# Retuned schedule of a raw-Bass DLRM tower: when field chunks are brought in relative to the interaction steps, and how thickly the previous trip's MLP matmuls are interleaved

A Trainium2 kernel in raw Bass, reviewed for correctness before it was run.

## The reference

~~~python
import numpy as np
import jax
import jax.numpy as jnp
def _softmax(x, axis=-1):
    return jax.nn.softmax(x, axis=axis)
def _gelu(x):
    return jax.nn.gelu(x, approximate=True)
def _silu(x):
    return jax.nn.silu(x)
def _sigmoid(x):
    return jax.nn.sigmoid(x)
def _layernorm(x, axis=-1, eps=1e-05):
    m = jnp.mean(x, axis=axis, keepdims=True)
    v = jnp.var(x, axis=axis, keepdims=True)
    return (x - m) / jnp.sqrt(v + eps)
def _scatter_add(tgt, idx, src, axis=0):
    return tgt.at[idx].add(src)
def _segment_sum(src, seg, n):
    return jax.ops.segment_sum(src, seg, n)
kernel_name = 'mk_dlrm_tower_d1_rec_r8_b8f143'
def setup_inputs(seed: int=0):
    np.random.seed(seed)
    _w = jnp.asarray
    def _rec_inputs():
        import jax
        import jax.numpy as jnp
        _tk = jax.random.key(seed)
        dense_ctx = jax.random.normal(jax.random.fold_in(_tk, 190), (2048, 16), jnp.float32)
        ids = jnp.stack([jax.random.randint(jax.random.fold_in(_tk, 200 + f), (2048,), 0, v, jnp.int32) for f, v in enumerate([1000, 125000, 12500, 12500, 1000, 1250, 1000, 1000, 12500, 1000, 1000, 1000, 1250, 125000, 1000, 1000, 125000, 1250, 125000, 1250, 1250, 125000, 125000, 12500, 1000, 12500, 1000, 125000, 1250, 1000, 1000, 1000, 1250, 1000, 1250, 1250, 1250, 1000, 12500])], axis=1)
        tbl_0 = 0.05 * jax.random.normal(jax.random.fold_in(_tk, 500 + 0), (1000, 32), jnp.float32)
        tbl_1 = 0.05 * jax.random.normal(jax.random.fold_in(_tk, 500 + 1), (125000, 32), jnp.float32)
        tbl_2 = 0.05 * jax.random.normal(jax.random.fold_in(_tk, 500 + 2), (12500, 32), jnp.float32)
        tbl_3 = 0.05 * jax.random.normal(jax.random.fold_in(_tk, 500 + 3), (12500, 32), jnp.float32)
        tbl_4 = 0.05 * jax.random.normal(jax.random.fold_in(_tk, 500 + 4), (1000, 32), jnp.float32)
        tbl_5 = 0.05 * jax.random.normal(jax.random.fold_in(_tk, 500 + 5), (1250, 32), jnp.float32)
        tbl_6 = 0.05 * jax.random.normal(jax.random.fold_in(_tk, 500 + 6), (1000, 32), jnp.float32)
        tbl_7 = 0.05 * jax.random.normal(jax.random.fold_in(_tk, 500 + 7), (1000, 32), jnp.float32)
        tbl_8 = 0.05 * jax.random.normal(jax.random.fold_in(_tk, 500 + 8), (12500, 32), jnp.float32)
        tbl_9 = 0.05 * jax.random.normal(jax.random.fold_in(_tk, 500 + 9), (1000, 32), jnp.float32)
        tbl_10 = 0.05 * jax.random.normal(jax.random.fold_in(_tk, 500 + 10), (1000, 32), jnp.float32)
        tbl_11 = 0.05 * jax.random.normal(jax.random.fold_in(_tk, 500 + 11), (1000, 32), jnp.float32)
        tbl_12 = 0.05 * jax.random.normal(jax.random.fold_in(_tk, 500 + 12), (1250, 32), jnp.float32)
        tbl_13 = 0.05 * jax.random.normal(jax.random.fold_in(_tk, 500 + 13), (125000, 32), jnp.float32)
        tbl_14 = 0.05 * jax.random.normal(jax.random.fold_in(_tk, 500 + 14), (1000, 32), jnp.float32)
        tbl_15 = 0.05 * jax.random.normal(jax.random.fold_in(_tk, 500 + 15), (1000, 32), jnp.float32)
        tbl_16 = 0.05 * jax.random.normal(jax.random.fold_in(_tk, 500 + 16), (125000, 32), jnp.float32)
        tbl_17 = 0.05 * jax.random.normal(jax.random.fold_in(_tk, 500 + 17), (1250, 32), jnp.float32)
        tbl_18 = 0.05 * jax.random.normal(jax.random.fold_in(_tk, 500 + 18), (125000, 32), jnp.float32)
        tbl_19 = 0.05 * jax.random.normal(jax.random.fold_in(_tk, 500 + 19), (1250, 32), jnp.float32)
        tbl_20 = 0.05 * jax.random.normal(jax.random.fold_in(_tk, 500 + 20), (1250, 32), jnp.float32)
        tbl_21 = 0.05 * jax.random.normal(jax.random.fold_in(_tk, 500 + 21), (125000, 32), jnp.float32)
        tbl_22 = 0.05 * jax.random.normal(jax.random.fold_in(_tk, 500 + 22), (125000, 32), jnp.float32)
        tbl_23 = 0.05 * jax.random.normal(jax.random.fold_in(_tk, 500 + 23), (12500, 32), jnp.float32)
        tbl_24 = 0.05 * jax.random.normal(jax.random.fold_in(_tk, 500 + 24), (1000, 32), jnp.float32)
        tbl_25 = 0.05 * jax.random.normal(jax.random.fold_in(_tk, 500 + 25), (12500, 32), jnp.float32)
        tbl_26 = 0.05 * jax.random.normal(jax.random.fold_in(_tk, 500 + 26), (1000, 32), jnp.float32)
        tbl_27 = 0.05 * jax.random.normal(jax.random.fold_in(_tk, 500 + 27), (125000, 32), jnp.float32)
        tbl_28 = 0.05 * jax.random.normal(jax.random.fold_in(_tk, 500 + 28), (1250, 32), jnp.float32)
        tbl_29 = 0.05 * jax.random.normal(jax.random.fold_in(_tk, 500 + 29), (1000, 32), jnp.float32)
        tbl_30 = 0.05 * jax.random.normal(jax.random.fold_in(_tk, 500 + 30), (1000, 32), jnp.float32)
        tbl_31 = 0.05 * jax.random.normal(jax.random.fold_in(_tk, 500 + 31), (1000, 32), jnp.float32)
        tbl_32 = 0.05 * jax.random.normal(jax.random.fold_in(_tk, 500 + 32), (1250, 32), jnp.float32)
        tbl_33 = 0.05 * jax.random.normal(jax.random.fold_in(_tk, 500 + 33), (1000, 32), jnp.float32)
        tbl_34 = 0.05 * jax.random.normal(jax.random.fold_in(_tk, 500 + 34), (1250, 32), jnp.float32)
        tbl_35 = 0.05 * jax.random.normal(jax.random.fold_in(_tk, 500 + 35), (1250, 32), jnp.float32)
        tbl_36 = 0.05 * jax.random.normal(jax.random.fold_in(_tk, 500 + 36), (1250, 32), jnp.float32)
        tbl_37 = 0.05 * jax.random.normal(jax.random.fold_in(_tk, 500 + 37), (1000, 32), jnp.float32)
        tbl_38 = 0.05 * jax.random.normal(jax.random.fold_in(_tk, 500 + 38), (12500, 32), jnp.float32)
        _rk = jax.random.fold_in(_tk, 7)
        W_top1 = 0.0363456 * jax.random.normal(jax.random.fold_in(_tk, 801), (757, 512), jnp.float32)
        W_top2 = 0.0441942 * jax.random.normal(jax.random.fold_in(_tk, 802), (512, 256), jnp.float32)
        W_top3 = 0.0625 * jax.random.normal(jax.random.fold_in(_tk, 803), (256, 1), jnp.float32)
        b_top1 = jnp.zeros((512,), jnp.float32)
        b_top2 = jnp.zeros((256,), jnp.float32)
        return (dense_ctx, ids, tbl_0, tbl_1, tbl_2, tbl_3, tbl_4, tbl_5, tbl_6, tbl_7, tbl_8, tbl_9, tbl_10, tbl_11, tbl_12, tbl_13, tbl_14, tbl_15, tbl_16, tbl_17, tbl_18, tbl_19, tbl_20, tbl_21, tbl_22, tbl_23, tbl_24, tbl_25, tbl_26, tbl_27, tbl_28, tbl_29, tbl_30, tbl_31, tbl_32, tbl_33, tbl_34, tbl_35, tbl_36, tbl_37, tbl_38, W_top1, b_top1, W_top2, b_top2, W_top3)
    dense_ctx, ids, tbl_0, tbl_1, tbl_2, tbl_3, tbl_4, tbl_5, tbl_6, tbl_7, tbl_8, tbl_9, tbl_10, tbl_11, tbl_12, tbl_13, tbl_14, tbl_15, tbl_16, tbl_17, tbl_18, tbl_19, tbl_20, tbl_21, tbl_22, tbl_23, tbl_24, tbl_25, tbl_26, tbl_27, tbl_28, tbl_29, tbl_30, tbl_31, tbl_32, tbl_33, tbl_34, tbl_35, tbl_36, tbl_37, tbl_38, W_top1, b_top1, W_top2, b_top2, W_top3 = _rec_inputs()
    def _L0_rec_setup():
        import jax, jax.numpy as jnp
        import numpy as np
        F = 39
        def _pair_indices(f):
            row, col = ([], [])
            for i in range(f - 1):
                for j in range(i + 1, f):
                    row.append(i)
                    col.append(j)
            return (np.array(row, np.int32), np.array(col, np.int32))
        ROW, COL = _pair_indices(F)
        key = jax.random.key(seed)
        k1, k2 = jax.random.split(key)
        B, k = (1024, 32)
        P = F * (F - 1) // 2
        inputs = jax.random.normal(k1, (B, F, k), dtype=jnp.float32)
        w = jax.random.normal(k2, (k, P, k), dtype=jnp.float32)
        return {'inputs': inputs, 'w': w}
    _L0_rec_all = _L0_rec_setup()
    _L0_rec_in = {k: v for k, v in _L0_rec_all.items() if k in ('w',)}
    del _L0_rec_all
    return {'dense_ctx': dense_ctx, 'ids': ids, 'tbl_0': tbl_0, 'tbl_1': tbl_1, 'tbl_2': tbl_2, 'tbl_3': tbl_3, 'tbl_4': tbl_4, 'tbl_5': tbl_5, 'tbl_6': tbl_6, 'tbl_7': tbl_7, 'tbl_8': tbl_8, 'tbl_9': tbl_9, 'tbl_10': tbl_10, 'tbl_11': tbl_11, 'tbl_12': tbl_12, 'tbl_13': tbl_13, 'tbl_14': tbl_14, 'tbl_15': tbl_15, 'tbl_16': tbl_16, 'tbl_17': tbl_17, 'tbl_18': tbl_18, 'tbl_19': tbl_19, 'tbl_20': tbl_20, 'tbl_21': tbl_21, 'tbl_22': tbl_22, 'tbl_23': tbl_23, 'tbl_24': tbl_24, 'tbl_25': tbl_25, 'tbl_26': tbl_26, 'tbl_27': tbl_27, 'tbl_28': tbl_28, 'tbl_29': tbl_29, 'tbl_30': tbl_30, 'tbl_31': tbl_31, 'tbl_32': tbl_32, 'tbl_33': tbl_33, 'tbl_34': tbl_34, 'tbl_35': tbl_35, 'tbl_36': tbl_36, 'tbl_37': tbl_37, 'tbl_38': tbl_38, 'W_top1': W_top1, 'b_top1': b_top1, 'W_top2': W_top2, 'b_top2': b_top2, 'W_top3': W_top3, 'L0_rec_w': _L0_rec_in['w']}
def reference(dense_ctx, ids, tbl_0, tbl_1, tbl_2, tbl_3, tbl_4, tbl_5, tbl_6, tbl_7, tbl_8, tbl_9, tbl_10, tbl_11, tbl_12, tbl_13, tbl_14, tbl_15, tbl_16, tbl_17, tbl_18, tbl_19, tbl_20, tbl_21, tbl_22, tbl_23, tbl_24, tbl_25, tbl_26, tbl_27, tbl_28, tbl_29, tbl_30, tbl_31, tbl_32, tbl_33, tbl_34, tbl_35, tbl_36, tbl_37, tbl_38, W_top1, b_top1, W_top2, b_top2, W_top3, L0_rec_w):
    import jax
    import jax.numpy as jnp
    def _L0_rec_ref(inputs, w):
        import jax, jax.numpy as jnp
        import numpy as np
        F = 39
        def _pair_indices(f):
            row, col = ([], [])
            for i in range(f - 1):
                for j in range(i + 1, f):
                    row.append(i)
                    col.append(j)
            return (np.array(row, np.int32), np.array(col, np.int32))
        ROW, COL = _pair_indices(F)
        p = inputs[:, ROW, :]
        q = inputs[:, COL, :]
        return jnp.einsum('bpc,apc,bpa->bp', p, w, q)
    e = jnp.stack([tbl_0[ids[:, 0]], tbl_1[ids[:, 1]], tbl_2[ids[:, 2]], tbl_3[ids[:, 3]], tbl_4[ids[:, 4]], tbl_5[ids[:, 5]], tbl_6[ids[:, 6]], tbl_7[ids[:, 7]], tbl_8[ids[:, 8]], tbl_9[ids[:, 9]], tbl_10[ids[:, 10]], tbl_11[ids[:, 11]], tbl_12[ids[:, 12]], tbl_13[ids[:, 13]], tbl_14[ids[:, 14]], tbl_15[ids[:, 15]], tbl_16[ids[:, 16]], tbl_17[ids[:, 17]], tbl_18[ids[:, 18]], tbl_19[ids[:, 19]], tbl_20[ids[:, 20]], tbl_21[ids[:, 21]], tbl_22[ids[:, 22]], tbl_23[ids[:, 23]], tbl_24[ids[:, 24]], tbl_25[ids[:, 25]], tbl_26[ids[:, 26]], tbl_27[ids[:, 27]], tbl_28[ids[:, 28]], tbl_29[ids[:, 29]], tbl_30[ids[:, 30]], tbl_31[ids[:, 31]], tbl_32[ids[:, 32]], tbl_33[ids[:, 33]], tbl_34[ids[:, 34]], tbl_35[ids[:, 35]], tbl_36[ids[:, 36]], tbl_37[ids[:, 37]], tbl_38[ids[:, 38]]], axis=1)
    z = _L0_rec_ref(e, L0_rec_w)
    z = z.reshape(z.shape[0], -1)
    h = jnp.concatenate([z, dense_ctx], axis=1)
    h = jnp.maximum(h @ W_top1 + b_top1, 0.0)
    h = jnp.maximum(h @ W_top2 + b_top2, 0.0)
    y = h @ W_top3
    return y
_drawn_inputs = setup_inputs
def setup_inputs(seed=0):
    import zlib
    import numpy as np
    out = dict(_drawn_inputs(seed))
    spreads = {'b_top1': (0.0, 0.1), 'b_top2': (0.0, 0.1)}
    factors = {}
    for name, (base, spread) in spreads.items():
        noise = np.random.default_rng([zlib.crc32(name.encode()), seed]).standard_normal(out[name].shape)
        drawn = base * np.exp(spread * noise) if base else spread * noise
        out[name] = jnp.asarray(drawn.astype(out[name].dtype))
    for name, factor in factors.items():
        out[name] = (out[name] * factor).astype(out[name].dtype)
    return out
~~~

## The kernel before

This version deadlocked:

~~~text
DeadlockException: Deadlock detected!
simulate(): machine quiescent with 10 timeline(s) still parked — deadlock:
  core 0 I-1149: parked on SemWait { wait: SyncWait { sync_type: semaphore, id: 111, ant_name: Some("s_eh"), wait_mode: sem_ge_imm, wait_value: Some(4), wait_reg: None }, receive_overhead_ns: 0 }
  core 0 I-1647: parked on SemWait { wait: SyncWait { sync_type: semaphore, id: 116, ant_name: Some("s_e41"), wait_mode: sem_ge_imm, wait_value: Some(64), wait_reg: None }, receive_overhead_ns: 12 }
  core 0 I-3263: parked on SemWait { wait: SyncWait { sync_type: semaphore, id: 110, ant_name: Some("s_tp"), wait_mode: sem_ge_imm, wait_value: Some(4), wait_reg: None }, receive_overhead_ns: 8 }
  core 0 I-3264: parked on DeviceAcquire { device: Engine { engine: Activation, component: WAIT_STAGE }, role: OTHER, parts: DeviceParts { mask: 65535, mode: 0 } }
  core 0 I-3266: parked on DeviceAcquire { device: Engine { engine: Activation, component: WAIT_STAGE }, role: OTHER, parts: DeviceParts { mask: 65535, mode: 0 } }
  core 0 I-3268: parked on DeviceAcquire { device: Engine { engine: Activation, component: WAIT_STAGE }, role: OTHER, parts: DeviceParts { mask: 65535, mode: 0 } }
  core 0 I-3270: parked on DeviceAcquire { device: Engine { engine: Activation, component: WAIT_STAGE }, role: OTHER, parts: DeviceParts { mask: 65535, mode: 0 } }
[cut]
~~~

~~~python
import numpy as np
import concourse.bass as bass
from concourse import mybir
from contextlib import ExitStack
P = 128
F = 39
D = 32
B = 2048
NB = 512
NT = B // NB
TPG = NB // P
C = P // D
NG = -(-F // C)
DENSE = 16
H1, H2 = 512, 256
PAIRS = F * (F - 1) // 2
def fields_in(g):
    return min(C, F - C * g)
def plan():
    units, steps, first_step = [], [], []
    for g in range(NG):
        first_step.append(len(steps))
        start = len(units)
        for gi in range(g + 1):
            js = range(C * g, C * g + fields_in(g))
            for j in js if gi < g else reversed(js):
                if C * gi < j:
                    units.append((g, gi, j))
        for u in range(start, len(units), 2):
            steps.append(list(range(u, min(u + 2, len(units)))))
    first_step.append(len(steps))
    return units, steps, first_step
UNITS, STEPS, FIRST_STEP = plan()
NU, NS = len(UNITS), len(STEPS)
STEP_OF = {u: n for n, us in enumerate(STEPS) for u in us}
UPT = P // C
NZ = -(-(PAIRS + DENSE) // P)
def place_sums():
    free = [(t, v % 4, C * (v // 4)) for t in range(NZ) for v in range(UPT)
            if not (t == NZ - 1 and v % 4 == 0 and C * (v // 4) < DENSE)]
    places, behind_two, behind_three = [], None, None
    for g, gi, j in UNITS:
        n = min(C, j - C * gi)
        if n == 1 and behind_three:
            place, behind_three = behind_three, None
        elif n == 2 and behind_two and behind_two[0] == free[0][0]:
            place, behind_two = behind_two, None
        else:
            place = free.pop(0)
            tile, quad, row = place
            if n == 2:
                behind_two = (tile, quad, row + 2)
            if n == 3 or (n == 2 and fields_in(g) < C):
                behind_three = (tile, quad, row + 3)
                behind_two = behind_two if n == 3 else None
        places.append(place)
    return places
PLACES = place_sums()
WP = 8
NP = NU // WP
SELW = 2 * D - 1
R = 5
assert NU % WP == 0 and NG % R == 0 and NG % 2 == 0
SMALL = 1
PER_TWO = 4
STEPS_BEFORE = 8
SPLIT_LAG = 0
BRING = {}
for g in range(2, NG):
    BRING.setdefault(FIRST_STEP[g - 1] + (0 if g - 1 <= SMALL else STEPS_BEFORE), []).append(g)
def at(t, per_group, n):
    return per_group * t + n
MLP = ([(1, m, k) for m in range(H1 // P) for k in range(NZ)]
       + [(2, m, k) for m in range(H2 // P) for k in range(H1 // P)]
       + [(3, 0, k) for k in range(H2 // P)])
LAYER_INPUTS = {1: NZ, 2: H1 // P, 3: H2 // P}
ITEM = {(1, m): m for m in range(H1 // P)} | {(2, m): H1 // P + m for m in range(H2 // P)} | {(3, 0): H1 // P + H2 // P}
NI = len(ITEM)
def mlp_pieces(batch):
    return MLP[batch * PER_TWO // 2:(batch + 1) * PER_TWO // 2]
Z_FREE = next(b for b in range(NS) if (1, H1 // P - 1, NZ - 1) in mlp_pieces(b))
def last_step_with(gi):
    return max(STEP_OF[u] for u in range(NU) if UNITS[u][1] == gi)
def last_step_of_tile(tile):
    return max(STEP_OF[u] for u in range(NU) if PLACES[u][0] == tile)
def pieces_with(g):
    def until(x):
        return min(NP, 2 + 3 * x) if x >= 0 else 0
    assert g + 1 == NG or WP * until(g) > STEPS[FIRST_STEP[g + 2] - 1][-1]
    return range(until(g - 1), until(g))
def pieces_until(g):
    return pieces_with(g - 1).stop if g else 1
def tower(nc, tables, ids, dense, w, w1, b1, w2, b2, w3, sel_in, ident_in, y):
    F32, F32R, I32 = mybir.dt.float32, mybir.dt.float32r, mybir.dt.int32
    ALU, ACT = mybir.AluOpType, mybir.ActivationFunctionType
    IDX_A = 5 * C
    with ExitStack() as ctx:
        def sb(name, shape, dt=F32):
            return ctx.enter_context(nc.sbuf_tensor(name, shape, dt))
        def sem(name):
            return ctx.enter_context(nc.semaphore(name))
        w4 = sb("w4", [P, NU, P], F32R)
        e_rows = sb("e_rows", [P, R, TPG, P])
        eT = sb("eT", [P, NG, NB])
        parts = sb("parts", [P, 2, 2, NB], F32R)
        e4 = sb("e4", [P, 2, C, NB], F32R)
        prod = sb("prod", [P, 4, 2, NB])
        zT = sb("zT", [P, NZ, NB])
        h1 = sb("h1", [P, H1 // P, NB])
        w1s = sb("w1s", [P, NZ, H1])
        w2s = sb("w2s", [P, H1 // P, H2])
        w3s = sb("w3s", [P, H2 // P])
        b1s = sb("b1s", [P, H1 // P])
        b2s = sb("b2s", [P, H2 // P])
        sel = sb("sel", [P, SELW])
        ident = sb("ident", [P, P])
        dense_g = sb("dense_g", [P, TPG, DENSE])
        idx_a = sb("idx_a", [P, IDX_A * TPG], I32)
        idx_b = sb("idx_b", [P, (F - IDX_A) * TPG], I32)
        stage = h1[:, :, :].rearrange("p m n -> p (m n)").rearrange("p (s n) -> p s n", s=2)
        h2 = zT[:, NZ - H2 // P:NZ, :]
        y_sb = h1[0:1, 0, :]
        scratch = nc.dram_tensor("scratch", (2, C, 2, D, NB), F32, kind="Internal").ap()
        u_ps = ctx.enter_context(nc.psum_tensor("u_ps", [P, 2, 2, NB], F32))
        z_ps = ctx.enter_context(nc.psum_tensor("z_ps", [P, 2, NB], F32))
        t_ps = ctx.enter_context(nc.psum_tensor("t_ps", [P, NB], F32))
        m_ps = ctx.enter_context(nc.psum_tensor("m_ps", [P, NB], F32))
        s_const = sem("s_const")
        s_mlpw = sem("s_mlpw")
        s_idxa = sem("s_idxa")
        s_idxb = sem("s_idxb")
        s_dense = sem("s_dense")
        s_rows = [sem(f"s_rows{r}") for r in range(R)]
        s_tp = sem("s_tp")
        s_eh = sem("s_eh")
        s_et = sem("s_et")
        s_el = sem("s_el")
        s_scr = sem("s_scr")
        s_e4 = [sem("s_e40"), sem("s_e41")]
        s_stage = [sem("s_stage0"), sem("s_stage1")]
        s_wh = sem("s_wh")
        s_wl = sem("s_wl")
        s_held = sem("s_held")
        s_pad = sem("s_pad")
        s_u = sem("s_u")
        s_mul = sem("s_mul")
        s_red = sem("s_red")
        s_z = sem("s_z")
        s_zc = sem("s_zc")
        s_m = sem("s_m")
        s_mc = sem("s_mc")
        s_y = sem("s_y")
        ROWS = 16 * TPG
        E4 = 16 * 2
        E4_GROUP = E4 * NG // 2
        def rows_count(g):
            return ROWS * sum(fields_in(x) for x in range(g % R, g + 1, R))
        def rows_group(g):
            return rows_count(NG - R + g % R)
        def e4_count(g):
            return E4 * (g // 2 + 1)
        def hold(eng):
            eng.sem_inc(s_held, 1)
        block = ctx.enter_context(nc.Block())
        @block.gpsimd
        def _(pool):
            def group(t, first):
                for g in range(NG):
                    if g == 0:
                        pool.wait_ge(s_idxa, at(t, 16, 16))
                        hold(pool)
                    if C * g == IDX_A:
                        pool.wait_ge(s_idxb, at(t, 16, 16))
                        hold(pool)
                    if not first or g >= R:
                        pool.wait_ge(s_tp, at(t, NG, g - R + 1))
                        hold(pool)
                    for q in range(fields_in(g)):
                        f = C * g + q
                        idx, col = (idx_a, f * TPG) if f < IDX_A else (idx_b, (f - IDX_A) * TPG)
                        for n in range(TPG):
                            pool.indirect_dma_start(
                                e_rows[:, g % R, n, D * q:D * q + D], None, tables[f],
                                bass.IndirectOffsetOnAxis(ap=idx[:, col + n:col + n + 1], axis=0),
                            ).then_inc(s_rows[g % R], 16)
            group(0, True)
            with pool.Fori(1, NT) as t:
                group(t, False)
        @block.sync
        def _(sp):
            def load_piece(k):
                if k >= NP:
                    return
                if k >= 2:
                    sp.wait_ge(s_wl, k - 1)
                for r in range(4):
                    sp.dma_start(stage[D * r:D * r + D, k % 2, :],
                                 w[:, k * WP * P:(k + 1) * WP * P]).then_inc(s_stage[k % 2], 16)
            def stack_chunk(t, g, first):
                nj = fields_in(g)
                here = scratch[g % 2, 0:nj]
                if not first or g >= 2:
                    sp.wait_ge(s_e4[g % 2], at(t, E4_GROUP, e4_count(g) - E4))
                    hold(sp)
                sp.wait_ge(s_eh, at(t, NG, g + 1))
                hold(sp)
                sp.dma_start(here[:, 0], parts[0:D * nj, g % 2, 0, :].bitcast(F32)).then_inc(s_scr, 16)
                sp.wait_ge(s_el, at(t, NG, g + 1))
                hold(sp)
                sp.dma_start(here[:, 1], parts[0:D * nj, g % 2, 1, :].bitcast(F32)).then_inc(s_scr, 16)
                if not first or g >= 2:
                    sp.wait_ge(s_u, at(t, NS, FIRST_STEP[g - 1] if g >= 2 else FIRST_STEP[NG - 1 + g] - NS))
                    hold(sp)
                sp.wait_ge(s_scr, at(t, 32 * NG, 32 * (g + 1)))
                hold(sp)
                for r in range(2):
                    sp.dma_start(e4[2 * D * r:2 * D * (r + 1), g % 2, 0:nj, :].bitcast(F32),
                                 here.rearrange("j h a n -> (h a) j n")).then_inc(s_e4[g % 2], 16)
            def group(t, first):
                if not first:
                    sp.wait_ge(s_z, at(t, 1, 0))
                    hold(sp)
                    sp.wait_ge(s_tp, at(t, NG, 0))
                    hold(sp)
                dense_rows = dense[0:1] if first else dense[bass.ds(t, 1)]
                idx_rows = ids[0:1] if first else ids[bass.ds(t, 1)]
                next_rows = ids[1:2] if first else ids[bass.ds(t + 1, 1)]
                sp.dma_start(idx_b[:, :], idx_rows[:, :, IDX_A * TPG:].rearrange("t p n -> p (t n)")).then_inc(s_idxb, 16)
                sp.dma_start(dense_g[:, :, :], dense_rows.rearrange("t p n d -> p (t n) d")).then_inc(s_dense, 16)
                for g in range(NG):
                    stack_chunk(t, g, first)
                    if first:
                        for k in pieces_with(g):
                            load_piece(k + 2)
                    if C * (g + 1) == IDX_A:
                        sp.dma_start(idx_a[:, :], next_rows[:, :, 0:IDX_A * TPG].rearrange("t p n -> p (t n)")).then_inc(s_idxa, 16)
            sp.dma_start(idx_a[:, :], ids[0, :, 0:IDX_A * TPG]).then_inc(s_idxa, 16)
            sp.dma_start(ident[:, :], ident_in).then_inc(s_const, 16)
            load_piece(0)
            sp.dma_start(sel[:, :], sel_in).then_inc(s_const, 16)
            load_piece(1)
            group(0, True)
            with sp.Fori(1, NT) as t:
                group(t, False)
            sp.wait_ge(s_idxa, 16 * (NT + 1))
        @block.tensor
        def _(pe):
            def transpose_chunk(t, g, first):
                pe.wait_ge(s_rows[g % R], at(t, rows_group(g), rows_count(g)))
                if not first or g >= 1:
                    pe.wait_ge(s_et, at(t, NG, g))
                n = D * fields_in(g)
                for b in range(TPG):
                    last = nc.tensor.transpose(t_ps[0:n, b * P:b * P + P], e_rows[:, g % R, b, 0:n], ident[:, :])
                last.then_inc(s_tp, 1)
            def interact(t, n, first):
                g = UNITS[STEPS[n][0]][0]
                if n in FIRST_STEP:
                    pe.wait_ge(s_e4[g % 2], at(t, E4_GROUP, e4_count(g)))
                    if first:
                        pe.wait_ge(s_wl, pieces_until(g))
                if n >= 2:
                    pe.wait_ge(s_mul, at(t, NS, n - 1))
                for i, u in enumerate(STEPS[n]):
                    last = nc.tensor.matmul(u_ps[:, n % 2, i, :], w4[:, u, :], e4[:, g % 2, UNITS[u][2] - C * g, :],
                                            start=True, stop=True)
                last.then_inc(s_u, 1)
            def reduce(t, batch, first):
                pe.wait_ge(s_mul, at(t, NS, batch[-1] + 1))
                for n in batch:
                    for i, u in enumerate(STEPS[n]):
                        tile, quad, row = PLACES[u]
                        opens = (tile, quad) not in [x[:2] for x in PLACES[:u]]
                        closes = (tile, quad) not in [x[:2] for x in PLACES[u + 1:]] and (tile, quad) != (NZ - 1, 0)
                        if tile >= 2 and tile not in [x[0] for x in PLACES[:u]]:
                            pe.wait_ge(s_zc, at(t, NZ, tile - 1))
                        last = nc.tensor.matmul(z_ps[D * quad:D * quad + D, tile % 2, :],
                                                sel[:, D - 1 - row:2 * D - 1 - row], prod[:, n % 4, i, :],
                                                start=opens, stop=closes, skip_group_check=True)
                    last.then_inc(s_red, 1)
            def add_dense(t):
                pe.wait_ge(s_dense, at(t, 16, 16))
                for b in range(TPG):
                    last = nc.tensor.matmul(z_ps[0:DENSE, (NZ - 1) % 2, b * P:b * P + P], dense_g[:, b, :],
                                            ident[:, :], start=False, stop=b == TPG - 1, skip_group_check=True)
                last.then_inc(s_z, 1)
            def mlp_piece(t, layer, m, k):
                if (layer, m, k) == (1, 0, 0):
                    pe.wait_ge(s_mlpw, 16 * 5)
                    pe.wait_ge(s_zc, at(t, NZ, NZ))
                elif k == 0:
                    pe.wait_ge(s_mc, at(t, NI, ITEM[layer, m]))
                stop = k == LAYER_INPUTS[layer] - 1
                if layer == 1:
                    last = nc.tensor.matmul(m_ps[:, :], w1s[:, k, m * P:m * P + P], zT[:, k, :], start=k == 0, stop=stop)
                elif layer == 2:
                    last = nc.tensor.matmul(m_ps[:, :], w2s[:, k, m * P:m * P + P], h1[:, k, :], start=k == 0, stop=stop)
                else:
                    last = nc.tensor.matmul(m_ps[0:1, :], w3s[:, k:k + 1], h2[:, k, :], start=k == 0, stop=stop)
                if stop:
                    last.then_inc(s_m, 1)
            def group(t, first):
                transpose_chunk(t, 0, first)
                transpose_chunk(t, 1, first)
                for n in range(0, NS + 2, 2):
                    for x in range(n, min(n + 2, NS)):
                        for g in BRING.get(x, ()):
                            transpose_chunk(t, g, first)
                        interact(t, x, first)
                    if not first:
                        for piece in mlp_pieces(n // 2):
                            mlp_piece(t - 1, *piece)
                    if n >= 2:
                        reduce(t, range(n - 2, min(n, NS)), first)
                add_dense(t)
            pe.wait_ge(s_const, 32)
            group(0, True)
            with pe.Fori(1, NT) as t:
                group(t, False)
            for piece in MLP:
                mlp_piece(NT - 1, *piece)
        @block.scalar
        def _(act):
            def take_chunk(t, g, first):
                n = D * fields_in(g)
                if not first or g >= 2:
                    act.wait_ge(s_scr, at(t, 32 * NG, 32 * (g - 1)))
                act.wait_ge(s_tp, at(t, NG, g + 1))
                nc.scalar.copy(parts[0:n, g % 2, 0, :], t_ps[0:n, :]).then_inc(s_eh, 1)
                if not first:
                    act.wait_ge(s_mul, at(t, NS, last_step_with(g) + 1 - NS))
                nc.scalar.copy(eT[0:n, g, :], t_ps[0:n, :]).then_inc(s_et, 1)
            def weights_high(k):
                act.wait_ge(s_stage[k % 2], 64 * (k // 2 + 1))
                nc.scalar.copy(w4[:, k * WP:(k + 1) * WP, :].rearrange("p u n -> p (u n)"),
                               stage[:, k % 2, :]).then_inc(s_wh, 1)
            def take_z(t, tile, first):
                if tile < NZ - 1:
                    act.wait_ge(s_red, at(t, NS, last_step_of_tile(tile) + 1))
                else:
                    act.wait_ge(s_z, at(t, 1, 1))
                if not first and tile == 0:
                    act.wait_ge(s_m, at(t - 1, NI, H1 // P))
                nc.scalar.copy(zT[:, tile, :], z_ps[:, tile % 2, :]).then_inc(s_zc, 1)
            def take_mlp(t, layer, m, dst):
                act.wait_ge(s_m, at(t, NI, ITEM[layer, m] + 1))
                if layer == 1:
                    nc.scalar.activation(h1[:, m, :], m_ps[:, :], ACT.Relu, bias=b1s[:, m:m + 1]).then_inc(s_mc, 1)
                elif layer == 2:
                    nc.scalar.activation(h2[:, m, :], m_ps[:, :], ACT.Relu, bias=b2s[:, m:m + 1]).then_inc(s_mc, 1)
                else:
                    nc.scalar.copy(y_sb, m_ps[0:1, :]).then_inc(s_mc, 1)
                    act.wait_ge(s_mc, at(t, NI, NI))
                    act.sem_inc(s_held, 1)
                    act.dma_start(dst, y_sb).then_inc(s_y, 16)
            def group(t, first):
                for g in (0, 1):
                    take_chunk(t, g, first)
                    if first:
                        for k in pieces_with(g):
                            weights_high(k)
                for n in range(0, NS + 2, 2):
                    for x in (n, n + 1):
                        for g in BRING.get(x, ()):
                            take_chunk(t, g, first)
                            if first:
                                for k in pieces_with(g):
                                    weights_high(k)
                    if not first:
                        for layer, m, k in mlp_pieces(n // 2):
                            if k == LAYER_INPUTS[layer] - 1:
                                take_mlp(t - 1, layer, m, y[bass.ds(t - 1, 1), :])
                    for tile in range(NZ - 1):
                        if max(last_step_of_tile(tile) // 2 + 1, Z_FREE) == n // 2:
                            take_z(t, tile, first)
                take_z(t, NZ - 1, first)
                if not first:
                    act.wait_ge(s_y, at(t, 16, 0))
            for dst, src in ((w1s[:, :, :], w1), (w2s[:, :, :], w2), (w3s[:, :], w3), (b1s[:, :], b1), (b2s[:, :], b2)):
                act.dma_start(dst, src).then_inc(s_mlpw, 16)
            group(0, True)
            act.wait_ge(s_mlpw, 16 * 5)
            with act.Fori(1, NT) as t:
                group(t, False)
            for layer, m in ITEM:
                take_mlp(NT - 1, layer, m, y[NT - 1:NT, :])
            act.wait_ge(s_y, 16 * NT)
        @block.vector
        def _(dve):
            def split_chunk(t, g, first):
                n = D * fields_in(g)
                dve.wait_ge(s_et, at(t, NG, g + 1))
                nc.vector.tensor_tensor(parts[0:n, g % 2, 1, :], eT[0:n, g, :], parts[0:n, g % 2, 0, :].bitcast(F32),
                                        ALU.subtract).then_inc(s_el, 1)
            def weights_low(k):
                dve.wait_ge(s_wh, k + 1)
                piece = w4[P // 2:P, k * WP:(k + 1) * WP, :].rearrange("p u n -> p (u n)")
                nc.vector.tensor_tensor(piece, stage[P // 2:P, k % 2, :], piece.bitcast(F32),
                                        ALU.subtract).then_inc(s_wl, 1)
            def multiply(t, n, first):
                dve.wait_ge(s_u, at(t, NS, n + 1))
                if n >= 4:
                    dve.wait_ge(s_red, at(t, NS, n - 3))
                elif n == 0 and not first:
                    dve.wait_ge(s_red, at(t, NS, 0))
                k = len(STEPS[n])
                gi = [UNITS[u][1] for u in STEPS[n]]
                e = eT[:, gi[0]:gi[-1] + 1, :]
                if k == 2 and gi[0] == gi[1]:
                    e = e.broadcast_to([P, 2, NB])
                nc.vector.tensor_tensor(prod[:, n % 4, 0:k, :], u_ps[:, n % 2, 0:k, :], e,
                                        ALU.mult).then_inc(s_mul, 1)
            def group(t, first):
                for g in (0, 1):
                    split_chunk(t, g, first)
                    if first:
                        for k in pieces_with(g):
                            weights_low(k)
                for n in range(NS):
                    for g in BRING.get(n - SPLIT_LAG, ()):
                        split_chunk(t, g, first)
                        if first:
                            for k in pieces_with(g):
                                weights_low(k)
                    multiply(t, n, first)
            nc.vector.memset(eT[D * fields_in(NG - 1):P, NG - 1, :], 0.0).then_inc(s_pad, 1)
            dve.wait_ge(s_pad, 1)
            group(0, True)
            with dve.Fori(1, NT) as t:
                group(t, False)
def kernel(**inputs):
    import numpy as _np
    import concourse.bacc as _bacc
    from concourse import mybir as _mybir
    from concourse.bass_utils import run_bass_kernel_spmd as _run
    nc = _bacc.Bacc("TRN2", target_bir_lowering=False, num_devices=1)
    arrays = {}
    def give(name, a):
        a = _np.ascontiguousarray(a)
        arrays[f"in_{name}_dram"] = a
        return nc.dram_tensor(f"in_{name}_dram", a.shape, _mybir.dt.from_np(a.dtype), kind="ExternalInput").ap()
    tables = [give(f"tbl_{f}", inputs[f"tbl_{f}"]) for f in range(F)]
    ids = _np.asarray(inputs["ids"])
    by_group = ids.reshape(NT, TPG, P, F).transpose(0, 2, 3, 1).reshape(NT, P, F * TPG)
    ids_in = give("ids", _np.concatenate([by_group, _np.zeros_like(by_group[:1])]))
    dense = _np.asarray(inputs["dense_ctx"]).reshape(NT, TPG, P, DENSE).transpose(0, 2, 1, 3)
    dense_in = give("dense", dense)
    w = _np.asarray(inputs["L0_rec_w"])
    w1 = _np.asarray(inputs["W_top1"])
    w_units = _np.zeros((D, NU, C, D), w.dtype)
    w1_rows = _np.zeros((NZ * P, H1), w1.dtype)
    for u, (g, gi, j) in enumerate(UNITS):
        tile, quad, row = PLACES[u]
        for q in range(min(C, j - C * gi)):
            i = C * gi + q
            pair = i * F - i * (i + 1) // 2 + j - i - 1
            w_units[:, u, q, :] = w[:, pair, :]
            w1_rows[tile * P + D * quad + row + q] = w1[pair]
    w1_rows[(NZ - 1) * P:(NZ - 1) * P + DENSE] = w1[PAIRS:]
    w_in = give("w", w_units.reshape(D, NU * P))
    w1_in = give("w1", w1_rows.reshape(NZ, P, H1).transpose(1, 0, 2))
    w2_in = give("w2", _np.asarray(inputs["W_top2"]).reshape(H1 // P, P, H2).transpose(1, 0, 2))
    w3_in = give("w3", _np.asarray(inputs["W_top3"]).reshape(H2 // P, P).T)
    b1_in = give("b1", _np.asarray(inputs["b_top1"]).reshape(H1 // P, P).T)
    b2_in = give("b2", _np.asarray(inputs["b_top2"]).reshape(H2 // P, P).T)
    sel = _np.zeros((P, SELW), _np.float32)
    for p in range(P):
        sel[p, D - 1 + p // D] = 1.0
    sel_in = give("sel", sel)
    ident_in = give("ident", _np.eye(P, dtype=_np.float32))
    y = nc.dram_tensor("out_y_dram", (NT, NB), _mybir.dt.float32, kind="ExternalOutput").ap()
    tower(nc, tables, ids_in, dense_in, w_in, w1_in, b1_in, w2_in, b2_in, w3_in, sel_in, ident_in, y)
    r = _run(nc, [arrays], core_ids=[0])
    return r.results[0]["out_y_dram"].reshape(B, 1)
~~~

## The change

The kernel gathers embeddings, forms all 741 field-pair interactions with split float32r matmuls, and runs the three-layer MLP of one 512-row batch under the interactions of the next. The change brings chunk `g` in a fixed lead of 8 steps before the interactions that need it, but never before the previous chunk's interactions begin, so its e4 slot is already free. It also spreads the MLP at three matmuls per two batches instead of four, to load TensorE more evenly.

~~~diff
--- before.py
+++ after.py
@@ -60,15 +60,14 @@
 NP = NU // WP
 SELW = 2 * D - 1
 R = 5
 assert NU % WP == 0 and NG % R == 0 and NG % 2 == 0
-SMALL = 1
-PER_TWO = 4
-STEPS_BEFORE = 8
+PER_TWO = 3
+LEAD = 8
 SPLIT_LAG = 0
 BRING = {}
 for g in range(2, NG):
-    BRING.setdefault(FIRST_STEP[g - 1] + (0 if g - 1 <= SMALL else STEPS_BEFORE), []).append(g)
+    BRING.setdefault(max(FIRST_STEP[g - 1], FIRST_STEP[g] - LEAD), []).append(g)
 def at(t, per_group, n):
     return per_group * t + n
 MLP = ([(1, m, k) for m in range(H1 // P) for k in range(NZ)]
        + [(2, m, k) for m in range(H2 // P) for k in range(H1 // P)]
~~~

## The check

The check is the build for the chip, then a run in the instruction-level simulator with its race detector on. The run must end, and the outputs must be finite and agree with the reference within bounds. The ways it can end:

A. it passes
B. a data race: two accesses to the same memory (SBUF, PSUM or DRAM) that nothing orders, a PSUM bank conflict among them
C. a semaphore race: a wait that different increments can meet, or an increment or clear that is not ordered with a wait and can change what the wait sees
D. deadlock or hang: instructions wait on each other for ever, whether the build finds the cycle, the simulator stops, or the run times out
E. NaN or inf turns up in an output or on the way
F. wrong values: finite, but they differ from the reference by more than the check allows
G. a read of memory that was never written or still holds another tile's data, or an access out of bounds
H. the build refuses the kernel: no space, an operand or instruction that the hardware rules do not allow, or a check of the builder such as low-precision accumulation
I. the chip stops the program with an error

## The review, before the run

**Constants.** `NG`=10 and `NU`=200. `FIRST_STEP` = 0, 2, 6, 12, 20, 30, 42, 56, 72, 90, 105, so `NS`=105. The old rule put chunk 3 at 6+8=14, while `interact(12)` already waits for it. That explains the three parked waits: `s_tp`≥4, `s_eh`≥4 and `s_e41`≥64. The new rule gives chunks 2..9 the steps 2, 6, 12, 22, 34, 48, 64, 82. Each is below `FIRST_STEP[g]` and at or above `FIRST_STEP[g-1]`. The removed names are used nowhere else.

**Chunk chain, for deadlock.** `stack_chunk(g)` waits for `s_u` ≥ `FIRST_STEP[g-1]`, which PE has reached before it transposes chunk `g`. DVE's `split_chunk(g)` sits before `multiply(BRING)`. It needs ACT's `take_chunk(g)`, which needs a transpose issued before `interact(BRING)`. PE gets there with `s_mul` ≥ BRING-2, which DVE has already supplied. All bring steps are even, so PE, ACT and DVE meet them in one order.

**Weight pieces, first trip.** `load_piece(k)` waits for `s_wl` ≥ k-1. Around chunk 4, ACT's `weights_high(13)` needs load 13, which follows `stack_chunk(4)`. That needs `s_el`≥5 from DVE's split at step 12, ahead of `weights_low(11)`, and load 13 needs only `s_wl`≥12. There is no cycle, and the other chunks have the same shape. `pieces_until(9)`=25, so PE has seen every piece before `h1`, which aliases `stage`, is written.

**MLP rate.** There are 34 pieces. Even batches get one and odd batches two, ending at batch 22 (n=44). Batch 0 still holds `(1,0,0)`, whose wait `pe.wait_ge(s_zc, at(t, NZ, NZ))` frees `z_ps` for tiles 0 and 1 of the next trip, while the opening wait covers only `tile >= 2`. It precedes the first reduce at n=2. Batch 21 holds (2,1,3) and then (3,0,0), which waits for `s_mc`≥6. ACT evacuates in that same iteration with nothing blocking it.

**z_ps and zT.** Piece 23 falls in batch 15, so `Z_FREE`=15. The last steps of tiles 0..4 are 20, 37, 56, 73, 90, so `take_z` runs at n = 30, 38, 58, 74, 92. PE opens tiles 2..5 in the reduces at n = 40, 58, 74, 92 and needs `s_zc` ≥ 1, 2, 3, 4. Each of those was taken at an earlier n. Tile 0 waits for `s_m` ≥ 4 of the previous trip, so layer 1 has finished with `zT`. `h2` lies in zT tiles 4 and 5 and is last read at n=44, while `take_z(4)` comes at n=92.

**Other buffers.**
- `u_ps`: `interact(n)` waits for `s_mul` ≥ n-1. Across trips, the last reduce waits for all 105 multiplies.
- `prod`: four slots, guarded by `s_red` ≥ n-3, and at n=0 by all of the previous trip.
- `t_ps`: one bank, and the next transpose waits for `s_et`. `m_ps`: `s_mc` at each k=0; `(1,0,0)` is covered by `s_zc`, which follows the y copy on ACT.
- `parts`, `scratch`, `e4`: `s_scr`, `s_e4` and `s_u` counts match over trips (320, 160, 105 per trip).
- `eT`: rewritten only after `last_step_with(g)` of the previous trip.
- `e_rows`: gathers wait for `s_tp` ≥ 10t+g-4, which is the old occupant's transpose.
- y: `s_y` ≥ 16t before the trip ends, 64 at the end.

**Values.** `place_sums` takes 187 of 188 slots. Spill rows from narrow units add zeros, since their weights are zero and `eT[96:128, 9]` is memset. Quadrant 0 of tile 5 is opened over all 32 rows before `add_dense` accumulates. On has_written clearing, the Trainium skill's "PSUM — Partial Sum Buffer" page gives one bank by the quadrants written, so the four quadrants may open separately. The high and low halves carry all four product terms.

**Build.** Shapes and allocations are unchanged, and the previous version reached the simulator.

The place that deserves the least trust is the z_ps/zT reuse across trips, because `Z_FREE` moves with `PER_TWO` and tiles 0 and 1 have no opening wait of their own.

A 0.87, B 0.03, C 0.02, D 0.04, E 0.005, F 0.02, G 0.005, H 0.005, I 0.005

Forecast: A

## The result

The version passed the check.

## Why

**The earlier deadlock.** Each chunk `g` must be transposed on PE before `interact(FIRST_STEP[g])`, where `FIRST_STEP` is 0, 2, 6, 12, 20, 30, 42, 56, 72, 90, 105.

The old rule brought chunk 3 in at 6+8=14. In PE's code order `interact(12)` came first and `transpose_chunk(3)` later. `interact(12)` waits for `s_e4[1]` ≥ `e4_count(3)` = 64, and that count needs chunk 3's transpose. The printed parks agree: `s_e41` at 64, `s_tp` at 4 (the wait in `take_chunk`), `s_eh` at 4 (the wait in `stack_chunk`).

**The new bring points.** `max(FIRST_STEP[g - 1], FIRST_STEP[g] - LEAD)` gives 2, 6, 12, 22, 34, 48, 64, 82 for chunks 2 to 9. All lie below `FIRST_STEP[g]`, so the cycle is gone. Chunk 8 stays at 64 and chunk 9 moves later, from 80 to 82.

The `max` matters. Without it chunk 2 would get key -2, which no loop reaches. PE would then stop in `transpose_chunk(3)` at step 4 on `s_et` ≥ 3, while ACT waited in `take_chunk(3)` for `s_tp` ≥ 4 (not run).

**First-trip weights.** DVE runs `weights_low` before `multiply` of the same step. For chunks 2 to 7 the last piece of chunk `g` needs a load that SP issues after `stack_chunk(g)`, which waits for `s_u` ≥ `FIRST_STEP[g-1]`. PE can supply that count with `s_mul` ≥ `FIRST_STEP[g-1]`-2, and DVE has already passed `FIRST_STEP[g-1]` multiplies. Bringing one of chunks 3 to 7 in more than two steps before `FIRST_STEP[g-1]` would close a cycle through DVE (not run).

**MLP rate and z_ps.** With `PER_TWO = 3`, piece 23, the last of layer 1, falls in batch 15, so `Z_FREE` is 15. ACT takes tiles 0 to 4 at n = 30, 38, 58, 74, 92. PE opens tiles 2 to 5 in the reduces at n = 40, 58, 74, 92, under `pe.wait_ge(s_zc, at(t, NZ, tile - 1))`. Each opening needs a tile that ACT took at an earlier n.

The slack is limited. With `PER_TWO = 2`, piece 23 would move to batch 23. From the second trip on, PE would wait at n=40 for `s_zc` to count tile 0. ACT could take tile 0 only at n=46, after `s_m` from a matmul that PE issues later than that wait. That would deadlock (not run).

Tiles 0 and 1 of the next trip are freed by `pe.wait_ge(s_zc, at(t, NZ, NZ))` in `(1, 0, 0)`. That piece stays in batch 0, ahead of the first reduce at n=2.

**zT and h1 reuse.** Tile 0 is rewritten only after `act.wait_ge(s_m, at(t - 1, NI, H1 // P))`, so layer 1 has finished reading `zT`. `h2` shares tiles 4 and 5; its last reader is in batch 22 (n=44), and `take_z(4)` comes at n=92. `y_sb` shares `h1`, and `act.wait_ge(s_y, at(t, 16, 0))` closes each trip after the first.

**What the evidence does not settle.** The pass does not show which waits are tight. The two edits were run only together, so neither is tested alone. No timing is shown, so whether either made the kernel faster is unknown.

## On a chip

The simulator pass does not show chip speed or the accuracy of float32r on silicon; nothing shown settles either. By the Trainium skill's "PSUM — Partial Sum Buffer" page, the written bits of PSUM survive from earlier kernels, and the code meets that by opening each tile's quadrants with `start=opens`, but no chip run is shown.

## The review in hindsight

The forecast was right. Two computations decided it.

The first was the table of bring points against `FIRST_STEP`, which also explained the three printed semaphore waits of the earlier version. The second was the table of `take_z` positions (30, 38, 58, 74, 92) against the reduces that open tiles 2 to 5 (40, 58, 74, 92). Recounting `place_sums` gives the same 187 places and the same last steps 20, 37, 56, 73, 90.

Its choice of least-trusted place was sound: `Z_FREE` moves with `PER_TWO`. It stopped at showing that the order holds and did not give the margin. Piece 23 must come no later than batch 20, because PE's MLP pieces at n=40 precede the reduce that opens tile 2; batch 15 leaves five batches. That omission did not affect the verdict.

## What to carry to other kernels

When a schedule constant moves work between engines that each run a fixed instruction order, tabulate the position of every producer and of the wait that needs it, per engine, with the real numbers. The earlier version deadlocked because one chunk out of eight was brought in two steps after its consumer. Check the smallest indices separately, where a rule tuned for large groups can overshoot the consumer. Also recompute every position derived from the constant, as `Z_FREE` is here.
